# Three-slot ring for the dense one-hot operands of the first relational convolution, with the SBUF layout, producer lead and Scalar-engine waits rearranged to fit

A Trainium2 kernel in raw Bass, reviewed for correctness before it was run.

## The reference

~~~python
import numpy as np
import jax
import jax.numpy as jnp
def _softmax(x, axis=-1):
    return jax.nn.softmax(x, axis=axis)
def _gelu(x):
    return jax.nn.gelu(x, approximate=True)
def _silu(x):
    return jax.nn.silu(x)
def _sigmoid(x):
    return jax.nn.sigmoid(x)
def _layernorm(x, axis=-1, eps=1e-05):
    m = jnp.mean(x, axis=axis, keepdims=True)
    v = jnp.var(x, axis=axis, keepdims=True)
    return (x - m) / jnp.sqrt(v + eps)
def _scatter_add(tgt, idx, src, axis=0):
    return tgt.at[idx].add(src)
def _segment_sum(src, seg, n):
    return jax.ops.segment_sum(src, seg, n)
kernel_name = 'mk_gnn_resnorm_d2_gnn_r8_24da74'
def setup_inputs(seed: int=0):
    np.random.seed(seed)
    _w = jnp.asarray
    def _rec_inputs():
        import jax
        import jax.numpy as jnp
        _gk = jax.random.key(seed)
        x = -0.000202 + 1 * jax.random.normal(jax.random.fold_in(_gk, 1), (6250, 128), jnp.float32)
        _s = jax.random.randint(jax.random.fold_in(_gk, 2), (100000,), 0, 6250, jnp.int32)
        _d = jax.random.randint(jax.random.fold_in(_gk, 3), (100000,), 0, 6250, jnp.int32)
        _loop = jnp.arange(6250, dtype=jnp.int32)
        src = jnp.concatenate([_s, _d, _loop])
        dst = jnp.concatenate([_d, _s, _loop])
        _o = jnp.argsort(dst, stable=True)
        src = src[_o]
        dst = dst[_o]
        edge_type_5 = jax.random.randint(jax.random.fold_in(_gk, 12), (206250,), 0, 5, jnp.int32)
        node_type_3 = jax.random.randint(jax.random.fold_in(_gk, 13), (6250,), 0, 3, jnp.int32)
        return (x, src, dst, edge_type_5, node_type_3)
    x, src, dst, edge_type_5, node_type_3 = _rec_inputs()
    def _L0_gnn_setup():
        import jax, jax.numpy as jnp
        import numpy as np
        N_NODES = 6250
        N_EDGES = 75000
        HIDDEN = 128
        def _sage_conv(x, src, dst, Wl, bl, Wr):
            msg_sum = jax.ops.segment_sum(x[src], dst, num_segments=N_NODES)
            deg = jax.ops.segment_sum(jnp.ones((src.shape[0],), x.dtype), dst, num_segments=N_NODES)
            agg = msg_sum / jnp.maximum(deg, 1.0)[:, None]
            return agg @ Wl.T + bl + x @ Wr.T
        key = jax.random.key(seed)
        ks = jax.random.split(key, 8)
        x = jax.random.normal(ks[0], (N_NODES, HIDDEN), dtype=jnp.float32)
        edge_index = jax.random.randint(ks[1], (2, N_EDGES), 0, N_NODES, dtype=jnp.int32)
        s = 1.0 / np.sqrt(HIDDEN)
        W1l = jax.random.uniform(ks[2], (HIDDEN, HIDDEN), jnp.float32, -s, s)
        b1l = jax.random.uniform(ks[3], (HIDDEN,), jnp.float32, -s, s)
        W1r = jax.random.uniform(ks[4], (HIDDEN, HIDDEN), jnp.float32, -s, s)
        W2l = jax.random.uniform(ks[5], (HIDDEN, HIDDEN), jnp.float32, -s, s)
        b2l = jax.random.uniform(ks[6], (HIDDEN,), jnp.float32, -s, s)
        W2r = jax.random.uniform(ks[7], (HIDDEN, HIDDEN), jnp.float32, -s, s)
        return {'x': x, 'edge_index': edge_index, 'W1l': W1l, 'b1l': b1l, 'W1r': W1r, 'W2l': W2l, 'b2l': b2l, 'W2r': W2r}
    _L0_gnn_all = _L0_gnn_setup()
    _L0_gnn_in = {k: v for k, v in _L0_gnn_all.items() if k in ('W1l', 'b1l', 'W1r', 'W2l', 'b2l', 'W2r')}
    del _L0_gnn_all
    def _L1_gnn_setup():
        import jax, jax.numpy as jnp
        import numpy as np
        N = 6250
        E = 125000
        R = 5
        IN = 128
        TD = 128
        H = 128
        OUT = 128
        NT = 3
        D0 = IN + TD
        def rgcn_conv(x, src, dst, etype, W, root, bias):
            n = x.shape[0]
            seg = dst * R + etype
            x_src = x[src]
            agg = jax.ops.segment_sum(x_src, seg, num_segments=n * R)
            cnt = jax.ops.segment_sum(jnp.ones((src.shape[0],), x.dtype), seg, num_segments=n * R)
            agg = jnp.where(cnt[:, None] > 0, agg / jnp.maximum(cnt, 1.0)[:, None], 0.0)
            agg = agg.reshape(n, R, -1)
            return jnp.einsum('nrd,rdk->nk', agg, W) + x @ root + bias
        key = jax.random.key(seed)
        ks = jax.random.split(key, 16)
        s = 0.05
        return {'x': jax.random.normal(ks[0], (N, IN), jnp.float32), 'node_type': jax.random.randint(ks[1], (N,), 0, NT), 'edge_index': jax.random.randint(ks[2], (2, E), 0, N), 'edge_type': jax.random.randint(ks[3], (E,), 0, R), 'node_emb': jax.random.normal(ks[4], (NT, TD), jnp.float32) * s, 'W1': jax.random.normal(ks[5], (R, D0, D0), jnp.float32) * s, 'root1': jax.random.normal(ks[6], (D0, D0), jnp.float32) * s, 'b1': jnp.zeros((D0,), jnp.float32), 'W2': jax.random.normal(ks[7], (R, D0, H), jnp.float32) * s, 'root2': jax.random.normal(ks[8], (D0, H), jnp.float32) * s, 'b2': jnp.zeros((H,), jnp.float32), 'W3': jax.random.normal(ks[9], (R, H, OUT), jnp.float32) * s, 'root3': jax.random.normal(ks[10], (H, OUT), jnp.float32) * s, 'b3': jnp.zeros((OUT,), jnp.float32)}
    _L1_gnn_all = _L1_gnn_setup()
    _L1_gnn_in = {k: v for k, v in _L1_gnn_all.items() if k in ('node_emb', 'W1', 'root1', 'b1', 'W2', 'root2', 'b2', 'W3', 'root3', 'b3')}
    del _L1_gnn_all
    return {'x': x, 'src': src, 'dst': dst, 'edge_type_5': edge_type_5, 'node_type_3': node_type_3, 'L0_gnn_W1l': _L0_gnn_in['W1l'], 'L0_gnn_b1l': _L0_gnn_in['b1l'], 'L0_gnn_W1r': _L0_gnn_in['W1r'], 'L0_gnn_W2l': _L0_gnn_in['W2l'], 'L0_gnn_b2l': _L0_gnn_in['b2l'], 'L0_gnn_W2r': _L0_gnn_in['W2r'], 'L1_gnn_node_emb': _L1_gnn_in['node_emb'], 'L1_gnn_W1': _L1_gnn_in['W1'], 'L1_gnn_root1': _L1_gnn_in['root1'], 'L1_gnn_b1': _L1_gnn_in['b1'], 'L1_gnn_W2': _L1_gnn_in['W2'], 'L1_gnn_root2': _L1_gnn_in['root2'], 'L1_gnn_b2': _L1_gnn_in['b2'], 'L1_gnn_W3': _L1_gnn_in['W3'], 'L1_gnn_root3': _L1_gnn_in['root3'], 'L1_gnn_b3': _L1_gnn_in['b3']}
def reference(x, src, dst, edge_type_5, node_type_3, L0_gnn_W1l, L0_gnn_b1l, L0_gnn_W1r, L0_gnn_W2l, L0_gnn_b2l, L0_gnn_W2r, L1_gnn_node_emb, L1_gnn_W1, L1_gnn_root1, L1_gnn_b1, L1_gnn_W2, L1_gnn_root2, L1_gnn_b2, L1_gnn_W3, L1_gnn_root3, L1_gnn_b3):
    import jax
    import jax.numpy as jnp
    def _L0_gnn_ref(x, edge_index, W1l, b1l, W1r, W2l, b2l, W2r):
        import jax, jax.numpy as jnp
        import numpy as np
        N_NODES = 6250
        N_EDGES = 75000
        HIDDEN = 128
        def _sage_conv(x, src, dst, Wl, bl, Wr):
            msg_sum = jax.ops.segment_sum(x[src], dst, num_segments=N_NODES)
            deg = jax.ops.segment_sum(jnp.ones((src.shape[0],), x.dtype), dst, num_segments=N_NODES)
            agg = msg_sum / jnp.maximum(deg, 1.0)[:, None]
            return agg @ Wl.T + bl + x @ Wr.T
        src, dst = (edge_index[0], edge_index[1])
        h = jax.nn.relu(_sage_conv(x, src, dst, W1l, b1l, W1r))
        out = _sage_conv(h, src, dst, W2l, b2l, W2r)
        return out
    def _L1_gnn_ref(x, node_type, edge_index, edge_type, node_emb, W1, root1, b1, W2, root2, b2, W3, root3, b3):
        import jax, jax.numpy as jnp
        import numpy as np
        N = 6250
        E = 125000
        R = 5
        IN = 128
        TD = 128
        H = 128
        OUT = 128
        NT = 3
        D0 = IN + TD
        def rgcn_conv(x, src, dst, etype, W, root, bias):
            n = x.shape[0]
            seg = dst * R + etype
            x_src = x[src]
            agg = jax.ops.segment_sum(x_src, seg, num_segments=n * R)
            cnt = jax.ops.segment_sum(jnp.ones((src.shape[0],), x.dtype), seg, num_segments=n * R)
            agg = jnp.where(cnt[:, None] > 0, agg / jnp.maximum(cnt, 1.0)[:, None], 0.0)
            agg = agg.reshape(n, R, -1)
            return jnp.einsum('nrd,rdk->nk', agg, W) + x @ root + bias
        src, dst = (edge_index[0], edge_index[1])
        h = jnp.concatenate([x, node_emb[node_type]], axis=-1)
        h = jax.nn.relu(rgcn_conv(h, src, dst, edge_type, W1, root1, b1))
        h = jax.nn.relu(rgcn_conv(h, src, dst, edge_type, W2, root2, b2))
        h = rgcn_conv(h, src, dst, edge_type, W3, root3, b3)
        return jax.nn.relu(h)
    edge_index = jnp.stack([src, dst])
    x = _layernorm(x + _L0_gnn_ref(x, edge_index, L0_gnn_W1l, L0_gnn_b1l, L0_gnn_W1r, L0_gnn_W2l, L0_gnn_b2l, L0_gnn_W2r), axis=-1)
    x = _layernorm(x + _L1_gnn_ref(x, node_type_3, edge_index, edge_type_5, L1_gnn_node_emb, L1_gnn_W1, L1_gnn_root1, L1_gnn_b1, L1_gnn_W2, L1_gnn_root2, L1_gnn_b2, L1_gnn_W3, L1_gnn_root3, L1_gnn_b3), axis=-1)
    return x
_drawn_inputs = setup_inputs
def setup_inputs(seed=0):
    import zlib
    import numpy as np
    out = dict(_drawn_inputs(seed))
    spreads = {'L1_gnn_b1': (0.0, 0.1), 'L1_gnn_b2': (0.0, 0.1), 'L1_gnn_b3': (0.0, 0.1)}
    factors = {}
    for name, (base, spread) in spreads.items():
        noise = np.random.default_rng([zlib.crc32(name.encode()), seed]).standard_normal(out[name].shape)
        drawn = base * np.exp(spread * noise) if base else spread * noise
        out[name] = jnp.asarray(drawn.astype(out[name].dtype))
    for name, factor in factors.items():
        out[name] = (out[name] * factor).astype(out[name].dtype)
    return out
~~~

## The kernel before

This version passed the check below.

Parts that the change does not touch are left out, as marked.

~~~python
from contextlib import ExitStack
import concourse.bass as bass
from concourse import mybir
P = 128
N_NODES = 6250
N_EDGES = 206250
FEAT = 128
WIDE = 256
RELATIONS = 5
NODE_TYPES = 3
EPS = 1e-5
NODE_TILES = -(-N_NODES // P)
NODES_PADDED = NODE_TILES * P
LAST_NODES = N_NODES - (NODE_TILES - 1) * P
EDGE_TILES = -(-N_EDGES // P)
EDGE_BLOCKS = -(-EDGE_TILES // P)
FULL_BLOCKS = EDGE_TILES // P
LAST_ROWS = N_EDGES // P - FULL_BLOCKS * P
LAST_EDGES = N_EDGES % P
TILES_PADDED = EDGE_BLOCKS * P
PAIRS = NODES_PADDED // 2
REAL_PAIRS = N_NODES // 2
PAIR_BLOCKS = -(-PAIRS // P)
PAIRS_PADDED = PAIR_BLOCKS * P
SPAN_BLOCKS = 5
SPANS = PAIR_BLOCKS // SPAN_BLOCKS
SPAN = SPAN_BLOCKS * P
assert SPANS * SPAN_BLOCKS == PAIR_BLOCKS and REAL_PAIRS * 2 == N_NODES
PIECES = 3
PLANES = NODE_TILES + 1
REAL_COLS = 2 * NODE_TILES
PAIR_COLS = 2 * PLANES
REL_COLS = 2 * NODE_TILES * RELATIONS
EXACT = 16
CHUNK_TILES = 3
CHUNK = CHUNK_TILES * P
CHUNKS = -(-NODE_TILES // CHUNK_TILES)
UNIT = 8
BATCH = 4
COUNT_UNITS = 3
CONVS = 3
GROUP = 4
GROUPS = EDGE_TILES // GROUP
assert GROUP * GROUPS == EDGE_TILES
SPREAD = 24
GROUP_COLS = SPREAD * RELATIONS
WINDOW_TILES = 2
WINDOW = WINDOW_TILES * P
RING = 2 * WINDOW
MESSAGES = 3
ROW = PIECES * FEAT
TYPE_WORDS = 4
TYPED_ROW = TYPE_WORDS + ROW
HALVES = 2
DENSE_ROW = HALVES * FEAT
MARGIN = 4
EDGES_A_NODE = N_EDGES / N_NODES
CHUNKS_DENSE = 7
DENSE_CHUNKS = (0, 7, 7)
DENSE_TILES = 4
DENSE_COLS = DENSE_TILES * P
DENSE_FIRST = NODE_TILES - CHUNKS_DENSE * DENSE_TILES
DENSE_PAIRS = CHUNKS_DENSE * DENSE_COLS // 2
FIRST_DENSE_PAIR = DENSE_FIRST * P // 2
FIRST_DENSE_SPAN = FIRST_DENSE_PAIR // SPAN
SPAN_PAIRS = [slice(max(FIRST_DENSE_PAIR, s * SPAN) - FIRST_DENSE_PAIR, min(PAIRS, (s + 1) * SPAN) - FIRST_DENSE_PAIR) for s in range(SPANS)]
STAGE_NODES = 32
STAGE_PAIRS = STAGE_NODES // 2
STAGES = CHUNKS_DENSE * DENSE_COLS // STAGE_NODES
CHUNK_STAGES = DENSE_COLS // STAGE_NODES
REL_BATCHES = DENSE_PAIRS // BATCH
COUPLES = DENSE_PAIRS // 2
STAGE_COUPLES = STAGE_PAIRS // 2
EMB_ROWS = (RELATIONS + 1) * NODE_TYPES
SLICE_TILES = (13, 12, 12, 12)
SLICES = len(SLICE_TILES)
SLICE_FIRST = [sum(SLICE_TILES[:n]) for n in range(SLICES)]
SLICE_RING = 3
PIECE_TILES = 7
PIECE_BLOCKS = NODE_TILES // PIECE_TILES
PIECE_RING = PIECE_BLOCKS
TASK_STEPS = NODE_TILES * HALVES
LOT_TILES = 2
LOT_RING = 3
LOTS = [(n, at, min(at + LOT_TILES, SLICE_TILES[n])) for n in range(SLICES) for at in range(0, SLICE_TILES[n], LOT_TILES)]
TASK_LOTS = len(LOTS)
LOT_OF_TILE = [l for l, (n, first, end) in enumerate(LOTS) for _ in range(first, end)]
LAST_LOTS = [max(l for l in range(TASK_LOTS) if LOTS[l][0] == n) for n in range(SLICES)]
def tiles_by_lot(lot):
    n, _, end = LOTS[lot % TASK_LOTS]
    return lot // TASK_LOTS * NODE_TILES + SLICE_FIRST[n] + end
assert PIECE_BLOCKS * PIECE_TILES == sum(SLICE_TILES) == NODE_TILES and len(LOT_OF_TILE) == NODE_TILES
class Plan:
    def __init__(self, conv):
# ... lines 95 to 147 left out
PLANS = [Plan(v) for v in range(CONVS)]
GROUPS_BEFORE = [sum(p.groups for p in PLANS[:v]) for v in range(CONVS + 1)]
WINDOWS_BEFORE = [sum(p.windows for p in PLANS[:v]) for v in range(CONVS + 1)]
TASKS_BEFORE = [sum(len(p.tasks) for p in PLANS[:v]) for v in range(CONVS + 1)]
BLOCKS_BEFORE = [0, 0, RELATIONS * PIECE_BLOCKS, (RELATIONS + 1) * PIECE_BLOCKS]
def chunk_tiles(c):
    return min(CHUNK_TILES, NODE_TILES - c * CHUNK_TILES)
def resnorm_gnn(nc, a, out):
    f32, f32r, i32, bf16, f16, f8 = mybir.dt.float32, mybir.dt.float32r, mybir.dt.int32, mybir.dt.bfloat16, mybir.dt.float16, mybir.dt.float8e4
    ALU, ACT, AX = mybir.AluOpType, mybir.ActivationFunctionType, mybir.AxisListType
    ds = bass.ds
    dram = lambda name, shape, dt=f32: nc.dram_tensor(name, shape, dt).ap()
# ... lines 160 to 178 left out
    GATHERED = [table_1, table_2.rearrange("n (r f) -> (n r) f", r=RELATIONS), table_3]
    ROWS = [TYPED_ROW, ROW, ROW]
    ctx = ExitStack()
    with ctx:
        sem = lambda name: ctx.enter_context(nc.semaphore(name))
        low_banks = [ctx.enter_context(nc.psum_tensor(f"bank{n}", [P, 512], f32)) for n in range(2)]
        couple_banks = [ctx.enter_context(nc.psum_tensor(f"couple_bank{n}", [P, 2, 512], f32)) for n in range(2)]
        high_banks = [ctx.enter_context(nc.psum_tensor(f"bank{n}", [P, 512], f32)) for n in range(6, 8)]
        bank = low_banks + [pair[:, n, :] for pair in couple_banks for n in range(2)] + high_banks
        SIZE = {f32: 4, f32r: 4, i32: 4, bf16: 2, f16: 2, f8: 1}
        FIRST, END = 16512, 229344
# ... lines 190 to 201 left out
        CONST = 0
# ... lines 203 to 210 left out
        X_BYTES = NODE_TILES * PIECES * P * 2
        A_BYTES = PLANES * CHUNK * 2
# ... lines 213 to 216 left out
        CODES = X2 + X_BYTES
        (lo_code, q_code, rd_code), HOT = lay(CODES, ("lo_code", [P, PAIRS, 2], f16), ("q_code", [P, PAIRS, 2], f16), ("rd_code", [P, PAIRS], f16))
        (lo_hot, q_hot, rd_hot), FIN = lay(HOT, ("lo_hot", [P, 2, UNIT, P], bf16), ("q_hot", [P, 2, UNIT, PAIR_COLS], bf16), ("rd_hot", [P, 2, UNIT, 2 * RELATIONS], bf16))
        FIN = max(FIN, HOT + 7680)
# ... lines 221 to 243 left out
        REL_CODE = passed_end + PAIR_BLOCKS * P * 4 - 2 * DENSE_PAIRS * 4
        (rel_code, lo_plain), rel_code_end = lay(REL_CODE, ("rel_code", [P, DENSE_PAIRS], f32), ("lo_plain", [P, DENSE_PAIRS], f32))
        REL_CODE_CHUNK = (REL_CODE - X2) // (PIECES * P * 2) // CHUNK_TILES
        assert REL_CODE >= X2 + CHUNK_TILES * PIECES * P * 2 and rel_code_end <= passed_end + PAIR_BLOCKS * P * 4
        assert slots_end <= CODES
        X_ROWS = X2 + X_BYTES - NODE_TILES * P * 4
        assert X_ROWS >= passed_end
        (x_f,), _ = lay(X_ROWS, ("x_f", [P, NODE_TILES, P], f32))
        (dst_T, typ_T, row_src, row_rel, code2, limit, base_f), tiles_end = lay(
            A1, ("dst_T", [P, TILES_PADDED], f32), ("typ_T", [P, TILES_PADDED], f32), ("row_src", [P, TILES_PADDED], i32),
            ("row_rel", [P, EDGE_TILES], i32), ("code2", [P, EDGE_TILES, 2], f16),
            ("limit", [1, GROUPS], f32), ("base_f", [1, GROUPS], f32))
        assert tiles_end <= X2
        code_f = dst_T[:, 0:EDGE_TILES]
        EMB_AT = 32
# ... lines 259 to 262 left out
        (count_of,), count_of_end = lay(weights_end, ("count_of", [P, RELATIONS, NODE_TILES], f32))
        (x1_T, typed_rows), codes_end = lay(CODES, ("x1_T", [P, NODES_PADDED], f32), ("typed_rows", [P, 2, CHUNK_TILES, TYPED_ROW], bf16))
        (w1_low, w1_root_low, count_all), low_end = lay(
            HOT, ("w1_low", [P, RELATIONS, WIDE], f32), ("w1_root_low", [P, WIDE], f32), ("count_all", [P, NODE_TILES * RELATIONS], f32))
        assert count_of_end <= A0 and codes_end <= HOT and low_end <= FIN
        (table_rows,), _ = lay(HOT, ("table_rows", [P, 2, RELATIONS * ROW], bf16))
        RING_COLS = (RING + SPREAD) * RELATIONS
        (inverse, h_wide), _ = lay(FIN, ("inverse", [P, 2, WINDOW * RELATIONS], f32), ("h_wide", [P, 2, CHUNK], f32))
        (scaled, rest_w, messages, group_hot, root_part, ring), ring_end = lay(
            A0, ("scaled", [P, RELATIONS, WINDOW], f32), ("rest_w", [P, RELATIONS * FEAT], f32),
            ("messages", [P, MESSAGES, GROUP, TYPED_ROW], bf16), ("group_hot", [P, MESSAGES, GROUP, GROUP_COLS], bf16), ("root_part", [P, NODES_PADDED], f32), ("ring", [P, 2, RING_COLS], f32))
        sums, type_sums = ring[:, 0, :], ring[0:NODE_TYPES, 1, :]
        all_end = ring_end - RING_COLS * 4
        (type_scaled, types_in, node_hot), types_end = lay(
            ring_end, ("type_scaled", [EMB_AT + EMB_ROWS, RELATIONS, WINDOW], f32),
            ("types_in", [NODE_TYPES, 2, WINDOW], i32), ("node_hot", [NODE_TYPES, WINDOW], f32))
        (lo_dense_hot, rel_hot, stage), stage_end = lay(
            types_end, ("lo_dense_hot", [P, 2, BATCH, P], bf16), ("rel_hot", [P, 2, BATCH, REL_COLS], bf16),
            ("stage", [P, 2, RELATIONS * NODE_TILES, STAGE_NODES], f8))
        (table_halves, first_x1), first_x1_end = lay(stage_end, ("table_halves", [P, 2, RELATIONS * DENSE_ROW], f32r), ("first_x1", [P, 2, WINDOW], f32))
        (lo_dense, rel_dense), rel_dense_end = lay(CODES, ("lo_dense", [P, DENSE_PAIRS], f32), ("rel_dense", [P, DENSE_PAIRS], f32))
        (iota_rel_i,), iota_rel_end = lay(types_end + 2048, ("iota_rel_i", [P, REL_COLS], i32))
        assert first_x1_end <= CODES and rel_dense_end <= CODES + NODES_PADDED * 4
        PIECE_BYTES, LOT_BYTES = PIECE_TILES * DENSE_ROW * 4, LOT_TILES * DENSE_COLS * 4
        piece_homes = [all_end + n * PIECE_BYTES for n in range(2)]
        lot_homes = [0, 0, all_end + 2 * PIECE_BYTES]
        assert lot_homes[2] + LOT_BYTES <= types_end
        (slices,), slices_end = lay(types_end, ("slices", [P, SLICE_RING, SLICE_TILES[0] * DENSE_COLS], f8))
        assert slices_end <= stage_end
        piece_homes += [slices_end + n * PIECE_BYTES for n in range(PIECE_RING - 2)]
        lot_homes[0:2] = [piece_homes[-1] + PIECE_BYTES + n * LOT_BYTES for n in range(2)]
        pieces = [lay(o, (f"pieces{n}", [P, PIECE_TILES, DENSE_ROW], f32r))[0][0] for n, o in enumerate(piece_homes)]
        lots = [lay(o, (f"lots{n}", [P, LOT_TILES, CHUNK_STAGES, STAGE_NODES], f32r))[0][0] for n, o in enumerate(lot_homes)]
        (inverse_of,), inverse_of_end = lay(lot_homes[1] + LOT_BYTES, ("inverse_of", [P, 2, DENSE_COLS], f32))
        assert inverse_of_end <= HOT
        TILE_BYTES, LATER_BYTES = -(-EDGE_TILES * 4 // 32) * 32, -(-GROUP * PLANS[1].groups * 4 // 32) * 32
        (relation_acc, w3, w3_root), dense_end = lay(
            X1, ("relation_acc", [P, CHUNKS_DENSE, DENSE_COLS], f32), ("w3", [P, RELATIONS, FEAT], f32), ("w3_root", [P, FEAT], f32))
        dense_scaled = [lay(weights_end - (2 - n) * TILE_BYTES + LATER_BYTES, (f"dense_scaled{n}", [P, DENSE_COLS], f32))[0][0] for n in range(2)]
        assert dense_end <= weights_end - 2 * TILE_BYTES and LATER_BYTES + DENSE_COLS * 4 <= TILE_BYTES
        (x1_window,), _ = lay(X1, ("x1_window", [P, 2, WINDOW], f32))
        (rel_rows, out_rows), rel_rows_end = lay(weights_end, ("rel_rows", [P, GROUP * PLANS[1].groups], i32), ("out_rows", [P, WINDOW_TILES, P], f32))
        assert rel_rows_end <= A0
        (h2_rows, h2_halves), h2_end = lay(HOT, ("h2_rows", [P, 2, WINDOW_TILES * ROW], bf16), ("h2_halves", [P, 2, WINDOW_TILES * DENSE_ROW], f32r))
        assert h2_end <= FIN
        padded, iotas, small_set = sem("padded"), sem("iotas"), sem("small_set")
        dst_in, typ_in, src_in, next_in, x_in, w_in, types_in_s = sem("dst_in"), sem("typ_in"), sem("src_in"), sem("next_in"), sem("x_in"), sem("w_in"), sem("types_loaded")
# ... lines 310 to 320 left out
        X_SLICES = 7
        X_SLICE = NODE_TILES // X_SLICES
        assert X_SLICE * X_SLICES == NODE_TILES
        FILLS = [("w", 0, 4)] + [(what, b, min(4, EDGE_BLOCKS - b)) for what in ("dst", "typ", "src") for b in range(0, EDGE_BLOCKS, 4)] + [("types", 0, 1)]
        TILE_FILLS = len(FILLS) - 2
        FILL_BANKS = [1, 2, 3]
        COUNT_BANK_P, TYPES_BANK = 0, 7
        bases_at = bank[TYPES_BANK][:, 64:64 + GROUPS]
        CODE_BANKS = [5, 6, 4]
        def prep_sync(sp):
# ... lines 331 to 351 left out
            for n, name in enumerate(["L1_gnn_b2", "L1_gnn_b3"]):
                sp.dma_start(bias[:, 4 + n:5 + n], a[name].rearrange("(p o) -> p o", o=1)).then_inc(bias_in, 16)
            sp.dma_start(emb_T[:, :], a["L1_gnn_node_emb"].rearrange("t p -> p t"), allow_slow_non_contiguous=True).then_inc(bias_in, 16)
            sp.wait_ge(packed, 1)
            sp.dma_start(words_d.rearrange("(b r) c -> r b c", r=P), word_i[:, :, :]).then_inc(words_out, 16)
# ... lines 357 to 452 left out
        def prep_tensor(pe):
# ... lines 454 to 482 left out
            pe.wait_ge(prep_kept, 1 + TILE_FILLS)
            pe.matmul(bases_at, ones_row[0:1, :], dst_T[0:1, 0:EDGE_TILES:GROUP], start=True, stop=True).then_inc(bases_psum, 1)
            def turn_span(s):
                pe.wait_ge(span_coded, s + 1)
# ... lines 487 to 513 left out
        def prep_vector(vec):
# ... lines 515 to 521 left out
            vec.tensor_scalar(ident16[:, :], iota_i[:, 0, :], j_col[:, 0:1], None, ALU.is_equal)
            vec.tensor_scalar(ident[:, :], iota_i[:, 0, :], j_col[:, 0:1], None, ALU.is_equal).then_inc(consts_made, 1)
            step(vec.tensor_scalar(j_real[:, :], j_col[:, :], 1.0, None, ALU.add))
            step(vec.scalar_tensor_tensor(out=j_real[:, :], in0=j_col[:, :], scalar=float(REAL_PAIRS), in1=j_real[:, :], op0=ALU.is_lt, op1=ALU.mult))
# ... lines 526 to 540 left out
            vec.wait_ge(packed, 1)
            vec.tensor_reduce(flags[:, 0:1], dst_next[:, :, :], AX.XY, ALU.max).then_inc(order_checked, 1)
            vec.wait_ge(order_checked, 1)
            vec.memset(q_hot[:, :, :, REAL_COLS:PAIR_COLS], 1.0)
# ... lines 545 to 610 left out
            def flags_of_slots():
                step(vec.tensor_scalar(tile_i[:, :], slot_words[:, :, P], 17, None, ALU.logical_shift_right))
                step(vec.tensor_tensor(within[:, :], tile_i[:, :], j_real[:, :], ALU.is_equal))
                vec.tensor_reduce(flags[:, 5:6], within[:, :], AX.X, ALU.max).then_inc(flags_made, 1)
            def types_of_nodes():
                vec.wait_ge(prep_psum, len(FILLS))
# ... lines 617 to 642 left out
        SECOND = [CHUNKS - 1, CHUNKS - 2] + list(range(CHUNKS - 2))
        TASKS = [(0, c) for c in range(CHUNKS)] + [(1, c) for c in SECOND]
        SLOTS = len(TASKS) + 2
        TICKS = 24
        assert CHUNK // 2 == TICKS * UNIT and CHUNKS % 2 == 1
        HALF = [c % 2 for c in range(CHUNKS)]
        units_of = lambda c: chunk_tiles(c) * P // 2 // UNIT
        units_before = lambda c: c * TICKS
        UNITS = units_before(CHUNKS - 1) + units_of(CHUNKS - 1)
        groups_of = lambda c: -(-units_of(c) // COUNT_UNITS)
        groups_before = lambda c: c * (TICKS // COUNT_UNITS)
        STEPS = NODE_TILES * PIECES
        BUILD_BANKS, SUM_BANKS, FIN_BANKS = (0, 1, 2, 3), (4, 5), (6, 7)
        COUNT_COLS = slice(BATCH * PAIR_COLS, BATCH * PAIR_COLS + UNIT * 2 * RELATIONS)
        assert COUNT_COLS.stop <= 512 and UNIT == 2 * BATCH
        units_kept = lambda c, n: units_before(c) + min(units_of(c), (n + 1) * COUNT_UNITS)
        SPANS_AT = {(0, 4 + 5 * n): n + 1 for n in range(SPANS - 1)}
        RELS_AT = {(at[0], at[1] + 2): n for at, n in SPANS_AT.items() if n >= FIRST_DENSE_SPAN}
        FLAGS_AT, TYPES_AT = (0, 23), (1, 6)
        CROWD_TICK = 3
        GATHER_AT, BAD_AT = (CHUNKS + 2, 18), (CHUNKS + 3, 2)
        LOADED = [c for c in SECOND if c < CHUNKS - 2]
# ... lines 665 to 667 left out
        def sage_sync(sp):
# ... lines 669 to 676 left out
            for s in range(SLOTS):
# ... lines 678 to 744 left out
                if CHUNKS <= k < len(TASKS):
# ... lines 746 to 750 left out
                    sp.wait_ge(x1_kept, k - CHUNKS + 1)
                    sp.dma_start(x1_d[:, c * CHUNK:c * CHUNK + tiles * P], x1_T[:, c * CHUNK:c * CHUNK + tiles * P]).then_inc(x1_spilled, 16)
        def sage_tensor(pe, turn_span, turn_rel):
            def build(s, u):
# ... lines 755 to 794 left out
            def finish(k, tick):
# ... lines 796 to 799 left out
                if conv == 0:
# ... lines 801 to 806 left out
                    if tick == 3:
# ... lines 808 to 810 left out
                        pe.matmul(odd[:, 0:cols], w_T[:, 0, :], mean[:, 0:cols], start=True, stop=False)
                        pe.matmul(odd[:, 0:cols], w_T[:, 1, :], x_T[:, 0:cols], start=False, stop=True).then_inc(sage_psum, 1)
                    if tick == 6:
                        pe.wait_ge(h_made, k + 1)
                        pe.matmul(even[:, 0:cols], w_T[:, 3, :], h_T[:, 0:cols], start=True, stop=True)
                        turn(odd, tiles, lambda t: h_T[:, t * P:(t + 1) * P]).then_inc(back_psum, 1)
                else:
                    seen = k - CHUNKS
                    if tick == 3:
# ... lines 820 to 822 left out
                        pe.wait_ge(x1_kept, seen)
                        pe.matmul(odd[:, 0:cols], w_T[:, 2, :], mean[:, 0:cols], start=True, stop=True).then_inc(sage_psum, 1)
                    if tick == 6:
                        pe.wait_ge(summed_up, seen + 1)
# ... lines 827 to 832 left out
            for s in range(SLOTS):
                k = s - 1
                for u in range(TICKS):
# ... lines 836 to 849 left out
                    if s == CHUNKS + 3 and u == TICKS - 1:
# ... lines 851 to 853 left out
                        for n in range(3):
                            cols = slice(n * 512, min((n + 1) * 512, RELATIONS * WIDE))
                            pe.matmul(bank[BUILD_BANKS[n]][0:NODE_TYPES, 0:cols.stop - cols.start], emb_T[:, :], low[:, cols], start=True, stop=True)
                        pe.matmul(bank[BUILD_BANKS[3]][0:NODE_TYPES, 0:WIDE], emb_T[:, :], w1_root_low[:, :], start=True, stop=True).then_inc(emb_psum, 1)
        def sage_scalar(act, keep_span, keep_rel):
            def evict(n):
# ... lines 860 to 944 left out
        def sage_vector(vec, span_codes, flags_of_slots, types_of_nodes):
            step = step_of(vec)
            def onehots(s, u):
# ... lines 948 to 959 left out
                vec.tensor_tensor(rd_hot[:, i % 2, :, :], iota_rd[:, :].unsqueeze(1).broadcast_to([P, UNIT, 2 * RELATIONS]),
                                  rd_code[:, pairs].unsqueeze(2).broadcast_to([P, UNIT, 2 * RELATIONS]), ALU.is_equal).then_inc(hot_made, 1)
            def degrees(s, n):
                g = groups_before(s) + n
# ... lines 964 to 1044 left out
            def crowded(c):
                cols = min(chunk_tiles(c) * P, N_NODES - c * CHUNK)
                vec.wait_ge(evicted, (units_before(c) + units_of(c)) * 2)
                if c:
                    vec.wait_ge(crowd_checked, c)
                vec.tensor_tensor(crowd[:, 0:cols], crowd[:, 0:cols], adjacency[HALF[c]][:, NODE_TILES, 0:cols], ALU.max).then_inc(crowd_checked, 1)
            def gather_flags():
                vec.wait_ge(crowd_checked, CHUNKS)
                step(vec.tensor_reduce(flags[:, 6:7], crowd[:, :], AX.X, ALU.max))
                step(vec.tensor_scalar(flags[:, 6:7], flags[:, 6:7], float(EXACT), None, ALU.is_ge))
                vec.tensor_reduce(flags[:, 7:8], flags[:, 0:7], AX.X, ALU.max).then_inc(flags_gathered, 1)
            def bad_flag():
                vec.wait_ge(flags_psum, 1)
# ... lines 1058 to 1060 left out
            for s in range(SLOTS):
# ... lines 1062 to 1081 left out
                if s == CHUNKS + 4:
                    vec.wait_ge(counts_in, 16)
                    vec.tensor_scalar(count_all[:, :], count_all[:, :], 1.0, None, ALU.max).then_inc(inverse_made, 1)
                    vec.wait_ge(inverse_made, 1)
                    vec.reciprocal(count_all[:, :], count_all[:, :]).then_inc(inverse_made, 1)
# ... lines 1087 to 1098 left out
        emb_in, typed_in = sem("emb_in"), sem("typed_in")
        rel_hot_made, rel_psum, stage_out = sem("rel_hot_made"), sem("rel_psum"), [sem(f"stage_out{n}") for n in range(2)]
        rel_evicted = sem("rel_evicted")
        rel_rows_in, w3_in = sem("rel_rows_in"), sem("w3_in")
        slice_in, piece_in = [sem(f"slice_in{n}") for n in range(2)], [sem(f"piece_in{n}") for n in range(3)]
        dense_marks, dense_kept, part_psum = sem("dense_marks"), sem("dense_kept"), sem("part_psum")
        lots_by_act = sem("lots_by_act")
        first_x1_in = [sem(f"first_x1_in{n}") for n in range(2)]
        inverse_of_in, x1_in = [sem(f"inverse_of_in{n}") for n in range(2)], [sem(f"x1_in{n}") for n in range(2)]
        LEAD = 2
        SUM_BANKS_G, DENSE_BANKS, WIDE_BANK, ROOT_BANK, TABLE_BANKS = (0, 1), (2, 3), 4, 5, (6, 7)
        PART_BANKS = TABLE_BANKS
        WIDE_1, ROOT_1 = bank[6][:, 0:2 * WINDOW], bank[6][:, 0:WINDOW]
        TABLES_1 = (bank[7][:, 0:3 * P], bank[6][:, WINDOW:WINDOW + 2 * P])
        TYPE_COLS = 128
        FIRST_CUT = 3 * P
        REL_TICK = 2
        BUILD_HALVES = PLANS[0].half_ticks - 2 * (REL_TICK + 1) - 4
        couple_half = lambda j: 2 * (REL_TICK + 1) + j * BUILD_HALVES // COUPLES
        couples_at, batches_at = {}, {}
        for j in range(COUPLES + 3):
            couples_at.setdefault(couple_half(j), []).append(j)
        for b in range(REL_BATCHES):
            batches_at.setdefault(couple_half(2 * b) - 1, []).append(b)
        assert BATCH == 4 and couple_half(COUPLES + 2) < PLANS[0].half_ticks and all(couple_half(2 * b - 3) < couple_half(2 * b) - 1 for b in range(2, REL_BATCHES))
        iota_rel = bank[5][:, 0:REL_COLS]
        emb_all, typed_all = emb_1[EMB_AT:EMB_AT + EMB_ROWS, 0:WIDE], type_scaled[EMB_AT:EMB_AT + EMB_ROWS, 0, :]
        WINDOWS_1, FINS_2, FINS_3 = PLANS[0].windows, len(PLANS[1].fins), len(PLANS[2].fins)
        assert PLANS[2].fins[-1] == ("chunk", 2 * CHUNKS_DENSE - 1)
        OUTS = FINS_3 + 1
        TILES_OUT = [len(range(n, NODE_TILES, 2)) for n in range(2)]
        ring_window = lambda v, w: slice(w % 2 * WINDOW * RELATIONS, (w % 2 * WINDOW + window_cols(v, w)) * RELATIONS)
        window_cols = lambda v, w: min(WINDOW_TILES, PLANS[v].tiles - w * WINDOW_TILES) * P
        SPILL = slice(RING * RELATIONS, RING_COLS)
        conv_of = lambda i: max(v for v in range(CONVS) if GROUPS_BEFORE[v] <= i)
        marks_of = lambda v, tiles: TASKS_BEFORE[v] * NODE_TILES + tiles
        lots_at = [{} for _ in PLANS]
        for v, plan in enumerate(PLANS):
            for u, half in enumerate(plan.lot_at):
                lots_at[v].setdefault(half, []).append(TASKS_BEFORE[v] * TASK_LOTS + u)
        def lots_made(lot):
            return lots_by_act, lot + 1
        def expand(engine, copy, lot):
            n, first, end = LOTS[lot % TASK_LOTS]
            J = lot // TASK_LOTS * SLICES + n
# ... lines 1144 to 1149 left out
        def conv_sync(sp):
            def load_inverse(v, w):
# ... lines 1152 to 1157 left out
                if v == 0:
# ... lines 1159 to 1163 left out
                    if w >= 2:
                        sp.wait_ge(window_psum, w - 1)
                    sp.dma_start(first_x1[:, w % 2, 0:window_cols(0, w)], x1_d[:, w * WINDOW:w * WINDOW + window_cols(0, w)]).then_inc(first_x1_in[w % 2], 16)
            def load_slice(v, j):
                J = TASKS_BEFORE[v] * SLICES + j
# ... lines 1169 to 1175 left out
            def load_block(v, m):
                M = BLOCKS_BEFORE[v] + m
# ... lines 1178 to 1185 left out
            def load_inverse_of(v, k):
                K = TASKS_BEFORE[v] + k
# ... lines 1188 to 1197 left out
            sp.wait_ge(inverse_out, 32)
            sp.wait_ge(x1_spilled, 16 * CHUNKS)
            sp.dma_start(lo_dense[:, :], lo_d).then_inc(dense_codes_in, 16)
            sp.dma_start(rel_dense[:, :], rel_d).then_inc(dense_codes_in, 16)
            for n in range(2):
                sp.wait_ge(typed_out[n], 16 * len(range(n, CHUNKS, 2)))
# ... lines 1204 to 1210 left out
            for w in range(WINDOWS_1):
                first = w * WINDOW
                if w == WINDOWS_1 - 1:
                    sp.wait_ge(rel_hot_made, REL_BATCHES)
                    sp.wait_ge(rel_psum, COUPLES)
                    for n in range(2):
                        sp.wait_ge(stage_out[n], 16 * SLICES * (STAGES // 2))
# ... lines 1218 to 1225 left out
                for t in range(PLANS[0].tiles_of(w)):
                    n = w * WINDOW_TILES + t
                    sp.wait_ge(low_made, ROW_SPLITS + n + 1)
                    sp.dma_start(table_2[first + t * P:first + (t + 1) * P, :], table_rows[:, n % 2, :]).then_inc(rows_out[n % 2], 16)
                    sp.dma_start(dense_2[first + t * P:first + (t + 1) * P, :], table_halves[:, n % 2, :].bitcast(f32)).then_inc(rows_out[n % 2], 16)
                if w + 2 < WINDOWS_1:
                    load_inverse(0, w + 2)
# ... lines 1233 to 1304 left out
        def conv_tensor(pe):
# ... lines 1306 to 1318 left out
                if v == 0:
                    for t in range(GROUP):
                        mm = pe.matmul(to[:, TYPE_COLS:TYPE_COLS + GROUP_COLS], messages[:, i % MESSAGES, t, 0:P], group_hot[:, i % MESSAGES, t, :],
                                       start=(t == 0), stop=(t == GROUP - 1))
                mm.then_inc(group_psum, 1)
            def build(j):
                b, m = divmod(2 * j, BATCH)
                if m == 0:
                    pe.wait_ge(rel_hot_made, b + 1)
                if j:
                    pe.wait_ge(rel_evicted, j)
                for q in range(2):
                    mm = pe.matmul(couple_banks[0][:, q, 0:REL_COLS], lo_dense_hot[:, b % 2, m + q, :], rel_hot[:, b % 2, m + q, :], start=True, stop=True)
                mm.then_inc(rel_psum, 1)
            def dense(v, step):
                plan = PLANS[v]
                k, at = divmod(step, TASK_STEPS)
                tile, half = divmod(at, HALVES)
                K, lot = TASKS_BEFORE[v] + k, (TASKS_BEFORE[v] + k) * TASK_LOTS + LOT_OF_TILE[tile]
                n, first, end = LOTS[LOT_OF_TILE[tile]]
                within = tile - SLICE_FIRST[n] - first
                M = BLOCKS_BEFORE[v] + (plan.tasks[k][1] * PIECE_BLOCKS if plan.by_relation else 0) + tile // PIECE_TILES
                if at == 0 and K >= 2:
                    pe.wait_ge(dense_kept, K - 1)
                if within == 0 and half == 0:
# ... lines 1344 to 1350 left out
            def part(k):
                K = TASKS_BEFORE[2] + k
# ... lines 1353 to 1369 left out
            def finish(v, i, n):
# ... lines 1371 to 1374 left out
                if v == 0:
                    if n == 1:
# ... lines 1377 to 1384 left out
                        for half in range(2):
# ... lines 1386 to 1390 left out
                            pe.matmul(to[half], w1_root[:, f_cols[half]], first_x1[:, w % 2, 0:cols], start=False, stop=False)
                        pe.matmul(to[1], emb_all[:, f_cols[1]], typed_all[:, 0:cols], start=False, stop=True).then_inc(window_psum, 1)
                    if n == 3:
                        pe.wait_ge(wide_made, w + 1)
# ... lines 1395 to 1401 left out
                elif v == 1:
                    if n == 2:
# ... lines 1404 to 1408 left out
                        for t in range(tiles):
                            pe.transpose(bank[ROOT_BANK][:, t * P:(t + 1) * P], h_wide[:, 1, t * P:(t + 1) * P], ident[:, :])
                        pe.matmul(bank[TABLE_BANKS[0]][:, 0:cols], w3_root[:, :], h_wide[:, 1, 0:cols], start=True, stop=True).then_inc(h2_turned, 1)
                else:
                    if n == 1 and kind == "window":
# ... lines 1414 to 1441 left out
        def evict(act, j):
            u, m = divmod(j, STAGE_COUPLES)
            act.wait_ge(rel_psum, j + 1)
            if m == 0 and u >= 2:
                act.wait_ge(stage_out[u % 2], 16 * SLICES * (u // 2))
# ... lines 1447 to 1449 left out
        def conv_scalar(act):
# ... lines 1451 to 1474 left out
            def finish(v, i, n):
# ... lines 1476 to 1499 left out
                elif v == 1:
# ... lines 1501 to 1516 left out
                    if n == 5:
                        act.wait_ge(rest_made, H2_SPLITS + i + 1)
                        act.copy(rows[:, :, 1, :], rest_w[:, 0:cols].rearrange("p (t f) -> p t f", f=P)).then_inc(middle_made, 1)
                        act.dma_start(dense_3[nodes, :].rearrange("(t p) f -> p t f", p=P), h2_halves[:, i % 2, 0:tiles * DENSE_ROW].rearrange("p (t f) -> p t f", f=DENSE_ROW).bitcast(f32)).then_inc(h2_out[i % 2], 16)
                    if n == 7:
                        act.wait_ge(low_made, H2_SPLITS + i + 1)
# ... lines 1523 to 1526 left out
                        act.wait_ge(variance, CHUNKS + i + 1)
                        act.activation(rstd[:, 0:tiles], moments[:, 0:tiles, 1], ACT.Sqrt, bias=eps[:, 0:1]).then_inc(deviation, 1)
                    if n == 7:
                        act.wait_ge(normed, CHUNKS + i + 1)
                        if i + 1 < FINS_3:
                            act.dma_start(out[nodes, :].rearrange("(t p) f -> p t f", p=P), out_rows[:, 0:tiles, :]).then_inc(out_stored, 16)
                        else:
                            whole = N_NODES - LAST_NODES - first
                            act.dma_start(out[first:first + whole, :].rearrange("(t p) f -> p t f", p=P), out_rows[:, 0:tiles - 1, :]).then_inc(out_stored, 16)
                            act.dma_start(out[first + whole:N_NODES, :], out_rows[0:LAST_NODES, tiles - 1, :]).then_inc(out_stored, 16)
            for v in range(CONVS):
                plan = PLANS[v]
                if v == 1:
                    act.wait_ge(x1_spilled, 16 * CHUNKS)
                    act.wait_ge(window_psum, WINDOWS_1)
                for half in range(plan.end):
                    if v == 0:
                        for j in couples_at.get(half, []):
                            if j < COUPLES:
                                evict(act, j)
                            if j - 3 >= 0 and (j - 3) % STAGE_COUPLES == STAGE_COUPLES - 1:
                                store_stage((j - 3) // STAGE_COUPLES)
                    for lot in lots_at[v].get(half, []):
                        expand(act, act.copy, lot).then_inc(lots_by_act, 1)
                    for i, n in plan.step_at.get(half, []):
                        finish(v, i, n)
        def conv_vector(vec):
            step = step_of(vec)
            def onehots(i):
                g = i - GROUPS_BEFORE[conv_of(i)]
                if i >= MESSAGES:
                    vec.wait_ge(group_psum, i - MESSAGES + 1)
                shape = [P, GROUP, GROUP_COLS // 2, 2]
                vec.tensor_tensor(group_hot[:, i % MESSAGES, :, :].rearrange("p k (c t) -> p k c t", t=2),
                                  iota16[:, 0:GROUP_COLS].rearrange("p (c t) -> p c t", t=2).unsqueeze(1).broadcast_to(shape),
                                  group_code[:, g * GROUP:(g + 1) * GROUP, :].unsqueeze(2).broadcast_to(shape), ALU.is_equal).then_inc(group_hot_made, 1)
            def dense_onehots(b):
                if b >= 2:
                    vec.wait_ge(rel_psum, (b - 1) * BATCH // 2)
                for m in range(BATCH):
                    vec.tensor_scalar(lo_dense_hot[:, b % 2, m, :], iota16[:, :], lo_dense[:, b * BATCH + m:b * BATCH + m + 1], None, ALU.is_equal)
                    op = vec.tensor_scalar(rel_hot[:, b % 2, m, :], iota_rel, rel_dense[:, b * BATCH + m:b * BATCH + m + 1], None, ALU.is_equal)
                op.then_inc(rel_hot_made, 1)
            def add(v, g):
                i = GROUPS_BEFORE[v] + g
                base = vec.value_load(base_i[0:1, g:g + 1], min_val=0, max_val=(RING - 1) * RELATIONS)
                vec.wait_ge(group_psum, i + 1)
                if i:
                    vec.wait_ge(sums_added, i)
                from_bank = bank[SUM_BANKS_G[i % 2]]
                if v == 0:
                    both = from_bank[:, 0:2 * TYPE_COLS].rearrange("p (k c) -> p k c", k=2)[:, :, 0:GROUP_COLS]
                    vec.tensor_tensor(ring[:, :, ds(base, GROUP_COLS)], ring[:, :, ds(base, GROUP_COLS)], both, ALU.add).then_inc(sums_added, 1)
                else:
                    vec.tensor_tensor(ring[:, 0, ds(base, GROUP_COLS)], ring[:, 0, ds(base, GROUP_COLS)], from_bank[:, 0:GROUP_COLS], ALU.add).then_inc(sums_added, 1)
            def dense_out(v, k):
                K = TASKS_BEFORE[v] + k
# ... lines 1584 to 1639 left out
            def finish(v, i, n):
# ... lines 1641 to 1646 left out
                if v == 0:
                    if n == 0:
                        scale(v, w)
                        vec.wait_ge(types_window_in[w % 2], 16 * (w // 2 + 1))
                        known = min(cols, N_NODES - w * WINDOW)
                        vec.tensor_scalar(node_hot[:, 0:known], types_in[:, w % 2, 0:known], j_col[0:NODE_TYPES, 0:1], None, ALU.is_equal).then_inc(nodes_spread, 1)
                    if n == 5:
                        row_pieces(w, 0, 0)
# ... lines 1655 to 1683 left out
                else:
                    if n == 0 and kind == "window":
                        scale(v, w)
                    if n == 2:
# ... lines 1688 to 1698 left out
                        step(vec.tensor_tensor(h_wide[:, 0, 0:cols], from_bank[:, 0:cols], root_part[:, nodes], ALU.add))
                        vec.scalar_tensor_tensor(out=h_wide[:, 0, 0:cols], in0=h_wide[:, 0, 0:cols], scalar=0.0, in1=x1_window[:, i % 2, 0:cols], op0=ALU.max, op1=ALU.add).then_inc(last_sum, 1)
                    if n == 4:
                        vec.wait_ge(last_turned, i + 1)
# ... lines 1703 to 1750 left out
        SEGMENTS = NODES_PADDED * RELATIONS
# ... lines 1752 to 1757 left out
        GENERAL_COUNTS = (dst_in, typ_in, src_in, next_in, x_in, types_in_s, bias_in, words_out, packed, order_checked, in_float, types_float, prep_psum,
# ... lines 1759 to 1761 left out
        GENERAL = [
# ... lines 1763 to 1771 left out
        TILE_LOADS = [0] + [2 + (not p["first"]) * p["outs"] + (p.get("residual") is not None) for p in GENERAL[1:]]
        TILE_STORES = [0] + [p["outs"] for p in GENERAL[1:]]
        WEIGHT_LOADS = [0] + [0 if "sage" in p else 2 for p in GENERAL[1:]]
        before = lambda counts, n: sum(counts[:n])
        GATHERING = [0] + [1] * (len(GENERAL) - 1)
        def general_scalar(act):
# ... lines 1778 to 1791 left out
            EMB_ROWS = 16 * P
# ... lines 1793 to 1799 left out
            EMB_DONE = t * EMB_ROWS + 16 * LAST_NODES
# ... lines 1801 to 1871 left out
        def general_tensor(pe):
            pe.sem_inc(general_entered, 1)
            pe.wait_ge(general_ready, 1)
            EMB_DONE = 16 * N_NODES
# ... lines 1876 to 1903 left out
        def general_vector(vec):
# ... lines 1905 to 1910 left out
            SPLIT_STEPS = 5
            FINISH = 2
            steps_before = lambda n: sum(EDGE_TILES * SPLIT_STEPS + 1 + (NODE_TILES * FINISH if m else 4) for m in range(n))
            for n, p in enumerate(GENERAL):
                R = p["relations"]
# ... lines 1916 to 1948 left out
                if n == 0:
                    vec.tensor_reduce(g_deg[:, :], g_sums[:, :].rearrange("p (d r) -> p d r", r=RELATIONS), AX.X, ALU.add).then_inc(gs_step, 1)
                    vec.wait_ge(gs_step, after + 1)
                    vec.tensor_scalar(g_sums[:, :], g_sums[:, :], 1.0, None, ALU.max).then_inc(gs_step, 1)
                    vec.tensor_scalar(g_deg[:, :], g_deg[:, :], 1.0, None, ALU.max).then_inc(gs_step, 1)
                    vec.wait_ge(gs_step, after + 3)
                    vec.reciprocal(g_deg[:, :], g_deg[:, :]).then_inc(gs_step, 1)
# ... lines 1956 to 1960 left out
                with vec.Fori(0, NODE_TILES) as t:
# ... lines 1962 to 1969 left out
                    if p.get("residual") is not None:
                        vec.wait_ge(gs_back, before_back(n) + t + 1)
                        if p["relu"]:
                            vec.scalar_tensor_tensor(out=g_res_rows[:, :], in0=bank[3][:, 0:P], scalar=0.0, in1=g_res_rows[:, :], op0=ALU.max, op1=ALU.add).then_inc(gs_step, 1)
                        else:
                            vec.tensor_tensor(g_res_rows[:, :], bank[3][:, 0:P], g_res_rows[:, :], ALU.add).then_inc(gs_step, 1)
# ... lines 1976 to 2023 left out
_INS = ['x', 'src', 'dst', 'edge_type_5', 'node_type_3', 'L0_gnn_W1l', 'L0_gnn_b1l', 'L0_gnn_W1r', 'L0_gnn_W2l', 'L0_gnn_b2l',
        'L0_gnn_W2r', 'L1_gnn_node_emb', 'L1_gnn_W1', 'L1_gnn_root1', 'L1_gnn_b1', 'L1_gnn_W2', 'L1_gnn_root2', 'L1_gnn_b2',
        'L1_gnn_W3', 'L1_gnn_root3', 'L1_gnn_b3']
def kernel(**inputs):
# ... lines 2028 to 2033 left out
    for name in _INS:
        v = np.ascontiguousarray(inputs[name])
        arrays[f"in_{name}"] = v
        aps[name] = nc.dram_tensor(f"in_{name}", v.shape, mb.dt.from_np(v.dtype), kind="ExternalInput").ap()
    out = nc.dram_tensor("out", (N_NODES, FEAT), mb.dt.float32, kind="ExternalOutput").ap()
# ... lines 2039 to 2041 left out
~~~

## The change

The dense count build of the first relational convolution used two slots for `lo_dense_hot` and `rel_hot`, so the Vector engine could run only one batch ahead of the matmuls. The change gives them `HOT_RING = 3` slots and issues each batch `HOT_LEAD = 3` half-ticks early, so TensorE waits less for one-hots. The larger ring no longer fits below `CODES` together with `table_halves`. That buffer therefore moves behind `lo_dense` and `rel_dense` in the space of the spilled `x1_T`, and the Scalar engine's wait for the spill moves to the start of convolution 0.

~~~diff
--- before.py
+++ after.py
@@ -68,8 +68,9 @@
 STAGE_PAIRS = STAGE_NODES // 2
 STAGES = CHUNKS_DENSE * DENSE_COLS // STAGE_NODES
 CHUNK_STAGES = DENSE_COLS // STAGE_NODES
 REL_BATCHES = DENSE_PAIRS // BATCH
+HOT_RING = 3
 COUPLES = DENSE_PAIRS // 2
 STAGE_COUPLES = STAGE_PAIRS // 2
 EMB_ROWS = (RELATIONS + 1) * NODE_TYPES
 SLICE_TILES = (13, 12, 12, 12)
@@ -276,12 +277,13 @@
         (type_scaled, types_in, node_hot), types_end = lay(
             ring_end, ("type_scaled", [EMB_AT + EMB_ROWS, RELATIONS, WINDOW], f32),
             ("types_in", [NODE_TYPES, 2, WINDOW], i32), ("node_hot", [NODE_TYPES, WINDOW], f32))
         (lo_dense_hot, rel_hot, stage), stage_end = lay(
-            types_end, ("lo_dense_hot", [P, 2, BATCH, P], bf16), ("rel_hot", [P, 2, BATCH, REL_COLS], bf16),
+            types_end, ("lo_dense_hot", [P, HOT_RING, BATCH, P], bf16), ("rel_hot", [P, HOT_RING, BATCH, REL_COLS], bf16),
             ("stage", [P, 2, RELATIONS * NODE_TILES, STAGE_NODES], f8))
-        (table_halves, first_x1), first_x1_end = lay(stage_end, ("table_halves", [P, 2, RELATIONS * DENSE_ROW], f32r), ("first_x1", [P, 2, WINDOW], f32))
-        (lo_dense, rel_dense), rel_dense_end = lay(CODES, ("lo_dense", [P, DENSE_PAIRS], f32), ("rel_dense", [P, DENSE_PAIRS], f32))
+        (first_x1,), first_x1_end = lay(stage_end, ("first_x1", [P, 2, WINDOW], f32))
+        (lo_dense, rel_dense, table_halves), rel_dense_end = lay(
+            CODES, ("lo_dense", [P, DENSE_PAIRS], f32), ("rel_dense", [P, DENSE_PAIRS], f32), ("table_halves", [P, 2, RELATIONS * DENSE_ROW], f32r))
         (iota_rel_i,), iota_rel_end = lay(types_end + 2048, ("iota_rel_i", [P, REL_COLS], i32))
         assert first_x1_end <= CODES and rel_dense_end <= CODES + NODES_PADDED * 4
         PIECE_BYTES, LOT_BYTES = PIECE_TILES * DENSE_ROW * 4, LOT_TILES * DENSE_COLS * 4
         piece_homes = [all_end + n * PIECE_BYTES for n in range(2)]
@@ -1112,16 +1114,17 @@
         TABLES_1 = (bank[7][:, 0:3 * P], bank[6][:, WINDOW:WINDOW + 2 * P])
         TYPE_COLS = 128
         FIRST_CUT = 3 * P
         REL_TICK = 2
+        HOT_LEAD = 3
         BUILD_HALVES = PLANS[0].half_ticks - 2 * (REL_TICK + 1) - 4
         couple_half = lambda j: 2 * (REL_TICK + 1) + j * BUILD_HALVES // COUPLES
         couples_at, batches_at = {}, {}
         for j in range(COUPLES + 3):
             couples_at.setdefault(couple_half(j), []).append(j)
         for b in range(REL_BATCHES):
-            batches_at.setdefault(couple_half(2 * b) - 1, []).append(b)
-        assert BATCH == 4 and couple_half(COUPLES + 2) < PLANS[0].half_ticks and all(couple_half(2 * b - 3) < couple_half(2 * b) - 1 for b in range(2, REL_BATCHES))
+            batches_at.setdefault(max(0, couple_half(2 * b) - HOT_LEAD), []).append(b)
+        assert BATCH == 4 and couple_half(COUPLES + 2) < PLANS[0].half_ticks and all(couple_half(2 * (b - HOT_RING) + 1) < couple_half(2 * b) - HOT_LEAD for b in range(HOT_RING, REL_BATCHES))
         iota_rel = bank[5][:, 0:REL_COLS]
         emb_all, typed_all = emb_1[EMB_AT:EMB_AT + EMB_ROWS, 0:WIDE], type_scaled[EMB_AT:EMB_AT + EMB_ROWS, 0, :]
         WINDOWS_1, FINS_2, FINS_3 = PLANS[0].windows, len(PLANS[1].fins), len(PLANS[2].fins)
         assert PLANS[2].fins[-1] == ("chunk", 2 * CHUNKS_DENSE - 1)
@@ -1327,9 +1330,9 @@
                     pe.wait_ge(rel_hot_made, b + 1)
                 if j:
                     pe.wait_ge(rel_evicted, j)
                 for q in range(2):
-                    mm = pe.matmul(couple_banks[0][:, q, 0:REL_COLS], lo_dense_hot[:, b % 2, m + q, :], rel_hot[:, b % 2, m + q, :], start=True, stop=True)
+                    mm = pe.matmul(couple_banks[0][:, q, 0:REL_COLS], lo_dense_hot[:, b % HOT_RING, m + q, :], rel_hot[:, b % HOT_RING, m + q, :], start=True, stop=True)
                 mm.then_inc(rel_psum, 1)
             def dense(v, step):
                 plan = PLANS[v]
                 k, at = divmod(step, TASK_STEPS)
@@ -1535,10 +1538,11 @@
                             act.dma_start(out[first:first + whole, :].rearrange("(t p) f -> p t f", p=P), out_rows[:, 0:tiles - 1, :]).then_inc(out_stored, 16)
                             act.dma_start(out[first + whole:N_NODES, :], out_rows[0:LAST_NODES, tiles - 1, :]).then_inc(out_stored, 16)
             for v in range(CONVS):
                 plan = PLANS[v]
+                if v == 0:
+                    act.wait_ge(x1_spilled, 16 * CHUNKS)
                 if v == 1:
-                    act.wait_ge(x1_spilled, 16 * CHUNKS)
                     act.wait_ge(window_psum, WINDOWS_1)
                 for half in range(plan.end):
                     if v == 0:
                         for j in couples_at.get(half, []):
@@ -1560,13 +1564,13 @@
                 vec.tensor_tensor(group_hot[:, i % MESSAGES, :, :].rearrange("p k (c t) -> p k c t", t=2),
                                   iota16[:, 0:GROUP_COLS].rearrange("p (c t) -> p c t", t=2).unsqueeze(1).broadcast_to(shape),
                                   group_code[:, g * GROUP:(g + 1) * GROUP, :].unsqueeze(2).broadcast_to(shape), ALU.is_equal).then_inc(group_hot_made, 1)
             def dense_onehots(b):
-                if b >= 2:
-                    vec.wait_ge(rel_psum, (b - 1) * BATCH // 2)
+                if b >= HOT_RING:
+                    vec.wait_ge(rel_psum, (b - HOT_RING + 1) * BATCH // 2)
                 for m in range(BATCH):
-                    vec.tensor_scalar(lo_dense_hot[:, b % 2, m, :], iota16[:, :], lo_dense[:, b * BATCH + m:b * BATCH + m + 1], None, ALU.is_equal)
-                    op = vec.tensor_scalar(rel_hot[:, b % 2, m, :], iota_rel, rel_dense[:, b * BATCH + m:b * BATCH + m + 1], None, ALU.is_equal)
+                    vec.tensor_scalar(lo_dense_hot[:, b % HOT_RING, m, :], iota16[:, :], lo_dense[:, b * BATCH + m:b * BATCH + m + 1], None, ALU.is_equal)
+                    op = vec.tensor_scalar(rel_hot[:, b % HOT_RING, m, :], iota_rel, rel_dense[:, b * BATCH + m:b * BATCH + m + 1], None, ALU.is_equal)
                 op.then_inc(rel_hot_made, 1)
             def add(v, g):
                 i = GROUPS_BEFORE[v] + g
                 base = vec.value_load(base_i[0:1, g:g + 1], min_val=0, max_val=(RING - 1) * RELATIONS)
~~~

## The check

The check is the build for the chip, then a run in the instruction-level simulator with its race detector on. The run must end, and the outputs must be finite and agree with the reference within bounds. The ways it can end:

A. it passes
B. a data race: two accesses to the same memory (SBUF, PSUM or DRAM) that nothing orders, a PSUM bank conflict among them
C. a semaphore race: a wait that different increments can meet, or an increment or clear that is not ordered with a wait and can change what the wait sees
D. deadlock or hang: instructions wait on each other for ever, whether the build finds the cycle, the simulator stops, or the run times out
E. NaN or inf turns up in an output or on the way
F. wrong values: finite, but they differ from the reference by more than the check allows
G. a read of memory that was never written or still holds another tile's data, or an access out of bounds
H. the build refuses the kernel: no space, an operand or instruction that the hardware rules do not allow, or a check of the builder such as low-precision accumulation
I. the chip stops the program with an error

## The review, before the run

**Ring counts: safe.** Batch b reuses the slot of batch b-3, whose couples are 2b-6 and 2b-5. So 2b-4 couples must be finished, and `(b - HOT_RING + 1) * BATCH // 2` is 2(b-2), the same number. The writer and the matmul both index `b % HOT_RING`. PE still waits `rel_hot_made, b + 1`.

**Schedule: probably safe.** The new assert needs couple 2b-5 at a strictly earlier half than batch b. `COUPLES` is 896. If convolution 0 has 403 groups and two halves per group, `BUILD_HALVES` is near 796, or 0.888 halves per couple. Five couples then span at least four halves, which exceeds the lead of 3. Vector's waits on PE point to earlier halves, so no cycle appears. Batch 0 moves from half 5 to half 3.

**Sizes: safe.** Relative to `types_end`:
- `lo_dense_hot` is 0–3072, `rel_hot` ends at 14832 (14848 rounded) and `stage` at 30528.
- `first_x1` ends at 32576.
- `slices` ends at 19968, below `stage_end`.
- In CODES, 7168 + 7168 + 10240 = 24576, under the 25088 bytes of `x1_T`.

**`iota_rel_i`: safe.** It covers 2048–4008. It now meets slot 2 of `lo_dense_hot` (batch 2) and the start of `rel_hot` slot 0. The first overlapping write also reads `iota_rel`, as before.

**`table_halves` against `x1_T`: safe.** The Scalar engine now waits `x1_spilled, 16 * CHUNKS` at v == 0. Vector reads codes that sync loads only after its own `x1_spilled` wait. The spill belongs to the earlier phase, so the moved wait cannot deadlock.

**`table_halves` against convolution 1's buffers: least trusted.** From `lay(A0, ...)`, `types_end` is A0 + 74592. The visible sizes suggest CODES is A0 + 114432, or `types_end` + 39840. The old `first_x1_end` of 37856 fits that, and the larger ring would not have fitted, which explains the move.

`table_halves` then occupies 54176–64416, with slot 1 from 59296. Five pieces of 7168 follow `slices_end`, so piece 6 is 48640–55808. `lots[0]` is 55808–59904, `lots[1]` is 59904–64000, and `inverse_of` starts at 64000. The new home therefore overlaps both of the first two lots, the tail of piece 6 and the head of `inverse_of`. The old home (25568–35808) touched only pieces 2 to 4. The asserts do not test this overlap.

The Scalar engine writes the lots through `expand(act, act.copy, lot)` from the start of v == 1. The visible guard there is only `act.wait_ge(window_psum, WINDOWS_1)`. That count is reached at step n == 1 of the last window, before its table matmuls and splits. Sync then waits `low_made, ROW_SPLITS + n + 1` and issues the `dense_2` store from `table_halves`, completing on `rows_out`. Tile 48 uses slot 0 and tile 47 slot 1.

The Trainium skill (DMA: Bandwidth & Descriptors) says that only a full completion count shows a DMA is done. No shown Scalar wait names `rows_out`.

`slice_in` could supply the order only if sync loaded the first slices after the last stores. The visible waits point the other way. At `w == WINDOWS_1 - 1`, sync waits `rel_hot_made`, `rel_psum` and `stage_out`, which are exactly the conditions for overwriting the hot and stage area with slices. That block precedes the last window's stores, so it looks like a prefetch. The first lots need neither pieces nor gathers. They can then overwrite `table_halves` while the last store still reads it.

**`first_x1`: probably safe.** It moves from the piece 4 range to piece 3. PE's last read precedes the final `window_psum`, and the blocks also depend on `dense_2`.

**Numerics and engine rules: safe.** Values, dtypes, PSUM banks and matmul flags are unchanged, and every ring slot is written before its read.

The remaining doubt is whether the omitted sync lines drain `rows_out` before the first slice load.

A 0.35, B 0.56, C 0.01, D 0.02, E 0.01, F 0.03, G 0.01, H 0.01, I 0.00

Forecast: B

## The result

The version failed with a data race.

~~~text
RaceCondition: Single-core race (core 0)
READ(table_halves_158) without proper synchronization with prior op WRITE(lots0_168) which is Activation instruction #3074, but this READ is only synchronized with Activation instructions through #3073. The current op is SDMA packets on HWDGE queue of SP (qSPDynamicHW) engines 0,1,2,3,4,5,6,7,8,9,10,11,12,13,14,15 (#640 on engine 0).
Prior Instruction I-18338 : ACT TensorCopy wait:S[slice_in0]>=16 out=[dt.float32r@lots0_168_set:[[1024, 128], [32, 16], [512, 2], [1, 32]]] in=[dt.float8e4@slices_160_set:[[19968, 128], [416, 16], [1, 64]]]  update:S[lots_by_act]++1
Current Instruction I-1327 :  SP DMACopy out=[dt.float32@dense_2_set+7864320:[[1280, 128], [1, 1280]]] in=[dt.float32@table_halves_158_set:[[2560, 128], [1, 1280]]] queue=qSPDynamicHW mode=Copy oob_is_err=True cce_op=AluOpType.bypass single_packet=False ant_dge_precooked=True  update:S[rows_out0]+=16
~~~

## The repair

A later version passed the same check. Against the failing version:

~~~diff
--- before.py
+++ after.py
@@ -1537,18 +1537,20 @@
                             whole = N_NODES - LAST_NODES - first
                             act.dma_start(out[first:first + whole, :].rearrange("(t p) f -> p t f", p=P), out_rows[:, 0:tiles - 1, :]).then_inc(out_stored, 16)
                             act.dma_start(out[first + whole:N_NODES, :], out_rows[0:LAST_NODES, tiles - 1, :]).then_inc(out_stored, 16)
             for v in range(CONVS):
                 plan = PLANS[v]
                 if v == 0:
                     act.wait_ge(x1_spilled, 16 * CHUNKS)
                 if v == 1:
                     act.wait_ge(window_psum, WINDOWS_1)
+                    for n in range(2):
+                        act.wait_ge(rows_out[n], 32 * TILES_OUT[n])
                 for half in range(plan.end):
                     if v == 0:
                         for j in couples_at.get(half, []):
                             if j < COUPLES:
                                 evict(act, j)
                             if j - 3 >= 0 and (j - 3) % STAGE_COUPLES == STAGE_COUPLES - 1:
                                 store_stage((j - 3) // STAGE_COUPLES)
                     for lot in lots_at[v].get(half, []):
                         expand(act, act.copy, lot).then_inc(lots_by_act, 1)
~~~

## Why

**The fault.** The change moves `table_halves` behind `rel_dense`:

`CODES, ("lo_dense", [P, DENSE_PAIRS], f32), ("rel_dense", [P, DENSE_PAIRS], f32), ("table_halves", [P, 2, RELATIONS * DENSE_ROW], f32r))`

Those bytes have a later tenant. With `types_end` as zero and CODES at 39840 (inferred, since the lines that lay out A0, A1 and X2 are left out), `table_halves` runs from 39840 + 2 × 7168 = 54176 to 64416. Slot 0 ends at 59296. `slices` ends at 19968 and five pieces of 7168 follow it, so `lots0` covers 55808–59904 and `lots1` 59904–64000. Slot 0 and `lots0` share 3488 bytes. The old home, 25568–35808, met pieces 2 to 4 and no lot.

The first writer of `lots0` in convolution 1 is the Scalar engine, through `expand(act, act.copy, lot)`. In the failing version its visible guards are its own program order and `act.wait_ge(window_psum, WINDOWS_1)`. PE increments `window_psum` at step n == 1 of a window, before that window's table rows are stored. The stores follow on SP, after `sp.wait_ge(low_made, ROW_SPLITS + n + 1)`, and their completion shows in `rows_out[n % 2]`. The Scalar engine did not wait for that.

**The message.** The prior write is an ACT copy into `lots0` that waits only on `S[slice_in0]>=16`. It reads the first 64 bytes of each 416-byte stage of `slices`, which is two tiles of 32. That is the first lot of a slice in ring slot 0.

The current operation is the SP store to `dense_2_set+7864320`, with `rows_out0` as its semaphore. Taken in elements, like the strides, 7864320 / 1280 = 6144 = 48 × 128. That is tile 48 (w = 24, t = 0), in slot 0. The store is ordered after ACT #3073, and the copy is #3074. The message lists the write as prior, so in the simulated order the lot was written before the store had read the table rows.

**What the old guard covered.** Before the change, these lot bytes lay in the range of `x1_T`, and the v == 1 wait on `x1_spilled` protected that tenant. The change moved this wait to v == 0, which fits the new use of the space by `table_halves`. It added no matching wait between `table_halves` and the lots.

**The repair.** Two lines remove the fault:

`for n in range(2):`
`act.wait_ge(rows_out[n], 32 * TILES_OUT[n])`

Each tile makes two stores, to `table_2` and `dense_2`, and each adds 16, hence 32. `TILES_OUT` is 25 and 24, so the waits are for 800 and 768. These are the full totals for both slots, so no store of the loop can be outstanding when they pass. Every lot copy of convolution 1 follows in Scalar program order. This is a cure: the store has completed before a lot copy of convolution 1 overwrites its source. The layout stays as it was.

**Not involved.** `HOT_RING`, `HOT_LEAD`, `batches_at`, the new assert, the `b % HOT_RING` indices and the `rel_psum` count in `dense_onehots` all remain in the version that passed. So does the moved `x1_spilled` wait.

**Not settled.** `table_halves` also overlaps piece 6 and the head of `inverse_of`. The repair adds nothing for their loads on SP, and the lines that order them are left out. The later run raised no race there. What the new wait costs in time is not shown, and no run with another home for `table_halves` beside the larger ring is shown.

## On a chip

Yes, it can do harm: the lot copy can replace table rows that the store has not yet read, so `dense_2` could get wrong values for the last tile, depending on timing. This rests on the code and on the Trainium skill (The Big Picture), which calls unsynchronised access to the same memory a real hazard; no chip run is shown.

## The review in hindsight

The review was right about the letter, the buffer and the pair of instructions. Two steps decided it. It worked out byte ranges and found that "The new home therefore overlaps both of the first two lots", an overlap that the visible asserts do not test. It then compared the guard with what was needed: `window_psum` counts a PE step that comes before the stores, and "No shown Scalar wait names `rows_out`."

It also weighed an indirect route, `slice_in`, and read the waits at `w == WINDOWS_1 - 1` as a likely prefetch of the slices, with a stated doubt about the omitted sync lines. The message agrees: the copy waited on `slice_in0` and nothing in that wait covered the store.

One point can be added. The review says `window_psum` is reached "before its table matmuls and splits", which holds for that count. The Scalar engine also runs its own convolution 0 finish steps earlier in its program, so the open window is narrower. It is the part that does not pass through the Scalar engine afterwards, ending with SP's stores. The message fits this, since the store was ordered after ACT through #3073. The forecast is unaffected.

## What to carry to other kernels

When a buffer moves to a new home, list by byte range every earlier and later tenant of that home, and name the wait between each neighbouring pair. A guard written for the old occupant need not cover the new one, and layout asserts on region ends do not show reuse over time. If the buffer's last reader is a DMA and the next writer is a compute engine, the writer needs an order that shows that DMA complete, such as its full completion count; a count from the compute step that fed it is too early.
